# A change to a kernel

A Trainium2 kernel in raw Bass. Each change is traced through the code before it is run; then its result is given, and at the end why.

## The inputs

From the reference program:

~~~python
kernel_name = 'mk_gnn_resnorm_d1_gnn_r8_cb563f'
_drawn_inputs = setup_inputs
def setup_inputs(seed: int=0):
    np.random.seed(seed)
    _w = jnp.asarray
    def _rec_inputs():
        import jax
        import jax.numpy as jnp
        _gk = jax.random.key(seed)
        x = -0.0008691 + 1 * jax.random.normal(jax.random.fold_in(_gk, 1), (12500, 128), jnp.float32)
        _s = jax.random.randint(jax.random.fold_in(_gk, 2), (100000,), 0, 12500, jnp.int32)
        _d = jax.random.randint(jax.random.fold_in(_gk, 3), (100000,), 0, 12500, jnp.int32)
        _loop = jnp.arange(12500, dtype=jnp.int32)
        src = jnp.concatenate([_s, _d, _loop])
        dst = jnp.concatenate([_d, _s, _loop])
        _o = jnp.argsort(dst, stable=True)
        src = src[_o]
        dst = dst[_o]
        return (x, src, dst)
    x, src, dst = _rec_inputs()
    def _L0_gnn_setup():
        import jax, jax.numpy as jnp
        import numpy as np
        N_NODES = 1250
        N_EDGES = 80000
        D_IN = 128
        D_OUT = 128
        key = jax.random.key(seed)
        ks = jax.random.split(key, 8)
        x = jax.random.normal(ks[0], (N_NODES, D_IN), dtype=jnp.float32)
        edge_index = jax.random.randint(ks[1], (2, N_EDGES), 0, N_NODES, dtype=jnp.int64)
        batch = jnp.zeros((N_NODES,), dtype=jnp.int64)
        s_in = 1.0 / np.sqrt(D_IN)
        s_out = 1.0 / np.sqrt(D_OUT)
        W_lin = jax.random.uniform(ks[2], (D_OUT, D_IN), jnp.float32, -s_in, s_in)
        b_lin = jax.random.uniform(ks[3], (D_OUT,), jnp.float32, -s_in, s_in)
        W_gate = jax.random.uniform(ks[4], (1, D_IN), jnp.float32, -s_in, s_in)
        b_gate = jax.random.uniform(ks[5], (1,), jnp.float32, -s_in, s_in)
        W_out = jax.random.uniform(ks[6], (D_OUT, D_OUT), jnp.float32, -s_out, s_out)
        b_out = jax.random.uniform(ks[7], (D_OUT,), jnp.float32, -s_out, s_out)
        return {'x': x, 'edge_index': edge_index, 'batch': batch, 'W_lin': W_lin, 'b_lin': b_lin, 'W_gate': W_gate, 'b_gate': b_gate, 'W_out': W_out, 'b_out': b_out}
    _L0_gnn_all = _L0_gnn_setup()
    _L0_gnn_in = {k: v for k, v in _L0_gnn_all.items() if k in ('W_lin', 'b_lin', 'W_gate', 'b_gate', 'W_out', 'b_out')}
    del _L0_gnn_all
    return {'x': x, 'src': src, 'dst': dst, 'L0_gnn_W_lin': _L0_gnn_in['W_lin'], 'L0_gnn_b_lin': _L0_gnn_in['b_lin'], 'L0_gnn_W_gate': _L0_gnn_in['W_gate'], 'L0_gnn_b_gate': _L0_gnn_in['b_gate'], 'L0_gnn_W_out': _L0_gnn_in['W_out'], 'L0_gnn_b_out': _L0_gnn_in['b_out']}
def setup_inputs(seed=0):
    import zlib
    import numpy as np
    out = dict(_drawn_inputs(seed))
    spreads = {}
    factors = {}
    for name, (base, spread) in spreads.items():
        noise = np.random.default_rng([zlib.crc32(name.encode()), seed]).standard_normal(out[name].shape)
        drawn = base * np.exp(spread * noise) if base else spread * noise
        out[name] = jnp.asarray(drawn.astype(out[name].dtype))
    for name, factor in factors.items():
        out[name] = (out[name] * factor).astype(out[name].dtype)
    return out
~~~

## The kernel

This version passes the check below. Parts that the changes do not touch are left out, as marked.

~~~python
import numpy as np
import concourse.bass as bass
from concourse import mybir
from contextlib import ExitStack
F32 = mybir.dt.float32
BF16 = mybir.dt.bfloat16
I32 = mybir.dt.int32
ALU = mybir.AluOpType
ACT = mybir.ActivationFunctionType
AX = mybir.AxisListType
ENGINE = mybir.EngineType
P = 128
NODES, FEAT, EDGES = 12500, 128, 212500
BLOCKS = -(-NODES // P)
LAST_ROWS = NODES - (BLOCKS - 1) * P
DST_BITS, ROW_BITS, PLACE_BITS = 14, 14, 7
KEY_BASE = 0x40000000
DST_MASK, ROW_MASK, PLACE_MASK, BLOCK_MASK = (1 << DST_BITS) - 1, (1 << ROW_BITS) - 1, P - 1, 127
LAST_KEY = KEY_BASE | (BLOCKS * P - 1) << DST_BITS
LOG_COLS, LOG_ROWS = 8, 7
BIG = 7
LOG_BIG = LOG_COLS + LOG_ROWS
LOG_KEYS = LOG_BIG + 3
BCOLS = 1 << LOG_COLS
COLS = BIG * BCOLS
KEYS = P * COLS
HALF = COLS // 2
BANK = 512
PARTS = [(0, 4), (4, 7)]
LAG = 2
MAIN_COLS = 1656
REST_ROWS, REST_COLS = 14, 38
KEY_COLS = MAIN_COLS + REST_COLS
TAIL_ROWS = 16
T = 40
TILES = -(-EDGES // P)
CHUNKS = -(-TILES // T)
SLOTS = TILES + BLOCKS - 1
ROUNDS = -(-SLOTS // T)
RING = 5
WINDOW = 4
BATCH = 4
NB = T // BATCH
WIDTH = FEAT + 1
ROW = FEAT + 2
NODE_ROWS, NODE_COLS = 125, 100
TURN = 3
X_PARTS = 4
BATCHES = [(at, min(TURN, NODE_COLS - at)) for at in range(0, NODE_COLS, TURN)]
NEG = -1.0e30
FAR = 1.0e6
GB = 7
GROUPS = BLOCKS // GB
Z = 4
def check_shapes():
    assert P * MAIN_COLS + REST_ROWS * REST_COLS == EDGES and NODE_ROWS * NODE_COLS == NODES and EDGES < KEYS and EDGES % P
    assert CHUNKS * T * P < KEYS and (WINDOW - 1) * T >= BLOCKS - 1 and NODES < BLOCKS * P
    assert RING == WINDOW + 1 and SLOTS - 1 <= TILES - 1 + BLOCKS - 1
    assert KEY_COLS <= COLS and PARTS[1][0] * BCOLS <= MAIN_COLS and HALF == GB * FEAT and GB == 7
    assert BLOCKS % GB == 0 and GROUPS % 2 == 0
def tiles_of(c):
    return min(T, TILES - c * T)
def batches_of(n):
    return -(-min(T, SLOTS - n * T) // BATCH)
def last_use(c):
    slot = min(c * T + T - 1 + BLOCKS - 1, SLOTS - 1)
    return sum(batches_of(n) for n in range(slot // T)) + (slot % T) // BATCH + 1
def batches_upto(n):
    return sum(batches_of(m) for m in range(n))
def slots_upto(n):
    return batches_upto(n) * BATCH
def as_float(bits):
    return float(np.array([bits], np.uint32).view(np.float32)[0])
def graph_attention(nc, x, src, dst, w_lin, b_lin, w_gate, b_gate, w_out, b_out, out):
    check_shapes()
    with ExitStack() as ctx:
        def sb(name, shape, dt=F32):
            return ctx.enter_context(nc.sbuf_tensor(name, shape, dt))
        def sem(name):
            return ctx.enter_context(nc.semaphore(name))
        table = nc.dram_tensor("node_table", (NODES, ROW), F32).ap()
        skeys = nc.dram_tensor("sorted_keys", (1 + KEYS + TAIL_ROWS * P,), I32).ap()
# ... lines 83 to 85 left out
        part_i = rows_b.ap().bitcast(I32)
        nodes_sb = sb("nodes_sb", [P, NODE_COLS * FEAT])
        node_x = nodes_sb[0:NODE_ROWS, 0:NODE_COLS * FEAT].rearrange("p (n f) -> p n f", f=FEAT)
        sums = nodes_sb[:, 0:BLOCKS * WIDTH]
        ring = sb("ring", [P, RING * T * ROW])
        node_rows = ring[0:NODE_ROWS, 0:NODE_COLS * ROW].rearrange("p (n f) -> p n f", f=ROW)
        chunk_rows = [ring[:, k * T * ROW:(k + 1) * T * ROW].rearrange("p (t f) -> p t f", f=ROW) for k in range(RING)]
        early = {}
        early_at = NODE_COLS * ROW
        def early_sb(width, rows=P):
            start = early_at + sum(early.values())
            early[start] = width
            assert start + width <= RING * T * ROW
            return ring[0:rows, start:start + width]
        nodes_t = [early_sb(TURN * NODE_ROWS) for k in range(2)]
        bg = sb("bg", [1, 1])
        iota_i, iota_row = early_sb(P).bitcast(I32), sb("iota_row", [P, P])
        part_idx_i, part_idx = sb("part_idx_i", [P, 1], I32), sb("part_idx", [P, 1])
        ident = sb("ident", [P, P])
        ones = sb("ones", [P, P])
        bit_i = sb("bit_i", [P, LOG_ROWS + 1], I32)
        signs = sb("signs", [P, LOG_ROWS + 1])
        flips = sb("flips", [P, LOG_ROWS])
        wl_sb, wo_sb, wo_t = early_sb(P), early_sb(P), early_sb(P)
        bl_col = sb("bl_col", [P, 1])
        wcg = early_sb(FEAT + 1)
        out_bias = sb("out_bias", [P, P])
        row_bias = early_sb(TURN * WIDTH, 1).rearrange("p (n f) -> p n f", f=WIDTH)
        zero_key = sb("zero_key", [1, 1], I32)
        eps_col = sb("eps_col", [P, 1])
        k3 = [sb(f"k3_{k}", [T, 3, P], I32) for k in range(2)]
        node_f = sb("node_f", [T, 3, P])
        node_i = node_f.ap().bitcast(I32)
        dst_r, row_r = sb("dst_r", [T, P], I32), sb("row_r", [T, P], I32)
        prev_place_i, block_i = sb("prev_place_i", [T, 1], I32), sb("block_i", [T, 1], I32)
        dst_f, block_f = sb("dst_f", [T, P]), sb("block_f", [T, 1])
        row_f = [sb(f"row_f{k}", [T, P]) for k in range(WINDOW)]
# ... lines 123 to 149 left out
        def group_in(buf, at):
            return buf[:, at:at + GB * FEAT].rearrange("p (c f) -> p c f", f=FEAT)
        in_ring = T * ROW // (GB * FEAT)
        x_ring = [(c, k) for c in (CHUNKS - 5, CHUNKS - 4) for k in range(in_ring)]
        x_sort = [group_in(buf, k * HALF) for buf in (rows_a, rows_b) for k in range(2)]
        x_at = x_sort + [group_in(ring, c % RING * T * ROW + k * GB * FEAT) for c, k in x_ring]
        set_of = ([0] * len(x_sort) + [1] * in_ring + [2] * in_ring)[:GROUPS]
        assert len(x_at) >= GROUPS and set_of[-1] == 2
        mixed = [group_in(buf, k * HALF) for buf in (turn_a, turn_b) for k in range(2)]
        warm = sb("warm", [P, 1])
        inv_den = sb("inv_den", [P, BLOCKS])
        stats = sb("stats", [P, GB, 6])
        mean_var = [sb(f"mean_var{k}", [P, GB, 2]) for k in range(2)]
        std, inv_std, shift = ([sb(f"{name}{k}", [P, GB]) for k in range(2)] for name in ("std", "inv_std", "shift"))
        bank = [ctx.enter_context(nc.psum_tensor(f"bank{k}", [P, 512], F32)) for k in range(8)]
        gate_rows = bank[4][0:T, 0:P]
        tile_pen_ps, tile_max_ps = bank[6][0:1, 384:384 + T], bank[5][0:1, 128:128 + T]
        ended_ps = bank[5][:, 256:256 + T]
        carry_ps = bank[5][0:T, 192:193]
        prep_ps, rows_ps = bank[6][:, 0:T], bank[5][:, 320:320 + T]
        expo_ps, drop_ps = bank[7][:, 0:T], bank[7][:, T:2 * T]
        def tile_ps(slot):
            return bank[slot // 2][:, (slot % 2) * 256:(slot % 2) * 256 + WIDTH]
        src_loaded, dst_loaded, x_loaded, weights_loaded = sem("src_loaded"), sem("dst_loaded"), [sem(f"x_loaded{q}") for q in range(X_PARTS)], sem("weights_loaded")
        iotas_ready, consts_ready = sem("iotas_ready"), sem("consts_ready")
        nodes_turned, nodes_copied, nodes_mixed, rows_kept, ones_ready = (
            sem("nodes_turned"), sem("nodes_copied"), sem("nodes_mixed"), sem("rows_kept"), sem("ones_ready"))
        table_stored, keys_stored, zero_ready = sem("table_stored"), sem("keys_stored"), sem("zero_ready")
        wo_turned, wo_copied, wc_ready, wc_copied = sem("wo_turned"), sem("wo_copied"), sem("wc_ready"), sem("wc_copied")
        steps_done, turned, turn_copied = ([sem(f"{name}{g}") for g in range(2)] for name in ("steps_done", "turned", "turn_copied"))
        part_stored = [sem(f"part_stored{g}") for g in range(2)]
        sums_blank = sem("sums_blank")
        ends_ready, ended_summed, slots_placed = sem("ends_ready"), sem("ended_summed"), sem("slots_placed")
        rows_chosen, places_ready, drops_chosen, drops_ready = sem("rows_chosen"), sem("places_ready"), sem("drops_chosen"), sem("drops_ready")
        k3_loaded = [sem(f"k3_loaded{k}") for k in range(2)]
        k3_used = sem("k3_used")
        prep_done, prep_turned, prep_copied = sem("prep_done"), sem("prep_turned"), sem("prep_copied")
        rows_gathered = [sem(f"rows_gathered{k}") for k in range(RING)]
        gates_turned, run_max_done, tile_max_turned, carry_done, carry_turned = (
            sem("gates_turned"), sem("run_max_done"), sem("tile_max_turned"), sem("carry_done"), sem("carry_turned"))
        expo_done, expo_turned, weights_ready, rows_weighed = sem("expo_done"), sem("expo_turned"), sem("weights_ready"), sem("rows_weighed")
        spread_done, tiles_summed, sums_added = sem("spread_done"), sem("tiles_summed"), sem("sums_added")
        x_in, x_biased = [sem(f"x_in{k}") for k in range(3)], sem("x_biased")
        dens_ready, pooled_ready, resid_ready = sem("dens_ready"), sem("pooled_ready"), sem("resid_ready")
        var_ready, std_ready, norm_ready, out_ready = sem("var_ready"), sem("std_ready"), sem("norm_ready"), sem("out_ready")
        stored = sem("stored")
        to_cols, to_rows = {}, {}
        steps = LOG_COLS * (LOG_COLS - 1) // 2
# ... lines 198 to 205 left out
        def cols_of(g):
            return slice(PARTS[g][0] * BCOLS, PARTS[g][1] * BCOLS)
        def banks_of(k, back, g):
            lo, hi = PARTS[g][0] * BCOLS, PARTS[g][1] * BCOLS
            for n in range(2):
                at = lo + n * BANK
                yield bank[4 * back + 2 * g + n], at, min(BANK, hi - at), 4 * (k - LOG_COLS - 1) + 2 * back + n + 1
        def loop(engine, start, end):
            return nc.Fori(start, end, engines=[engine], hint_back_edge=True)
        block = ctx.enter_context(nc.Block())
        def group_of(a, g, parts):
            if parts == "whole":
                return a[bass.ds(g * GB * P, GB * P), :].rearrange("(c p) f -> p c f", p=P)
            if parts == "full":
                return a[g * GB * P:g * GB * P + (GB - 1) * P, :].rearrange("(c p) f -> p c f", p=P)
            return a[NODES - LAST_ROWS:NODES, :]
        @block.sync
        def _(sp):
            main, rest = slice(0, P * MAIN_COLS), slice(P * MAIN_COLS, EDGES)
            sp.dma_start(src_i[:, 0:MAIN_COLS], src[main].rearrange("(p n) -> p n", n=MAIN_COLS)).then_inc(src_loaded, 16)
            sp.dma_start(src_i[0:REST_ROWS, MAIN_COLS:KEY_COLS], src[rest].rearrange("(p n) -> p n", n=REST_COLS)).then_inc(src_loaded, 16)
            sp.dma_start(dst_i[:, 0:MAIN_COLS], dst[main].rearrange("(p n) -> p n", n=MAIN_COLS)).then_inc(dst_loaded, 16)
            sp.dma_start(dst_i[0:REST_ROWS, MAIN_COLS:KEY_COLS], dst[rest].rearrange("(p n) -> p n", n=REST_COLS)).then_inc(dst_loaded, 16)
            for q in range(X_PARTS):
                cols = slice(q * NODE_COLS // X_PARTS, (q + 1) * NODE_COLS // X_PARTS)
                sp.dma_start(node_x[:, cols, :], x.rearrange("(p n) f -> p n f", n=NODE_COLS)[:, cols, :]).then_inc(x_loaded[q], 16)
            sp.wait_ge(rows_kept, len(BATCHES))
            sp.wait_ge(ones_ready, 1)
            sp.dma_start(table.rearrange("(p n) f -> p n f", n=NODE_COLS), node_rows).then_inc(table_stored, 16)
            sp.wait_ge(zero_ready, 1)
            sp.dma_start(skeys[0:1].rearrange("(a n) -> a n", a=1), zero_key[:, :]).then_inc(keys_stored, 16)
            sp.dma_start(skeys[1 + KEYS:].rearrange("(p n) -> p n", n=P), iota_i[0:TAIL_ROWS, :]).then_inc(keys_stored, 16)
            def load_x(g):
                x_set = x_in[set_of[g]]
                if g == GROUPS - 1:
                    sp.dma_start(x_at[g][:, 0:GB - 1, :], group_of(x, g, "full")).then_inc(x_set, 16)
                    sp.dma_start(x_at[g][0:LAST_ROWS, GB - 1, :], group_of(x, g, "rest")).then_inc(x_set, 16)
                else:
                    sp.dma_start(x_at[g][:, :, :], group_of(x, g, "whole")).then_inc(x_set, 16)
            def store_keys(g):
                sp.wait_ge(steps_done[g], all_steps)
                lo, hi = PARTS[g]
                sp.dma_start(skeys[1 + lo * P * BCOLS:1 + hi * P * BCOLS].rearrange("(b p c) -> p b c", p=P, c=BCOLS),
                             rows_a.ap().bitcast(I32)[:, cols_of(g)].rearrange("p (b c) -> p b c", c=BCOLS)).then_inc(part_stored[g], 16)
            def load_chunk(c):
                for shift in range(3):
                    sp.dma_start(k3[c % 2][:, shift, :],
                                 skeys[c * T * P + shift:(c + 1) * T * P + shift].rearrange("(t n) -> t n", n=P)).then_inc(k3_loaded[c % 2], 16)
            store_keys(0)
            sp.wait_ge(keys_stored, 32)
            sp.wait_ge(part_stored[0], 16)
            load_chunk(0)
            store_keys(1)
            sp.wait_ge(part_stored[1], 16)
            for g in range(len(x_sort)):
                load_x(g)
            for c in range(1, CHUNKS):
                sp.wait_ge(k3_used, c)
                load_chunk(c)
            for g in range(len(x_sort), GROUPS):
                sp.wait_ge(tiles_summed, last_use(x_ring[g - len(x_sort)][0]))
                load_x(g)
            for g in range(GROUPS):
                sp.wait_ge(out_ready, g + 1)
                if g == GROUPS - 1:
                    sp.dma_start(group_of(out, g, "full"), x_at[g][:, 0:GB - 1, :]).then_inc(stored, 16)
                    sp.dma_start(group_of(out, g, "rest"), x_at[g][0:LAST_ROWS, GB - 1, :]).then_inc(stored, 16)
                else:
                    sp.dma_start(group_of(out, g, "whole"), x_at[g][:, :, :]).then_inc(stored, 16)
            sp.wait_ge(stored, 16 * (GROUPS + 1))
        @block.gpsimd
        def _(pool):
            pool.iota(iota_i[:, :], [[1, P]], base=0, channel_multiplier=0)
            pool.iota(part_idx_i[:, :], [[1, 1]], base=0, channel_multiplier=1)
            pool.drain().then_inc(iotas_ready, 1)
            pool.memset(node_rows[:, :, 0:1], 1.0).then_inc(ones_ready, 1)
            pool.wait_ge(table_stored, 16)
            pool.memset(sums, 0.0).then_inc(sums_blank, 1)
            for c in range(CHUNKS):
                pool.wait_ge(prep_copied, c + 1)
                if c >= RING:
                    pool.wait_ge(tiles_summed, last_use(c - RING))
                for t in range(tiles_of(c)):
                    pool.indirect_dma_start(out=chunk_rows[c % RING][:, t, :], out_offset=None, in_=table[:, :],
                                            in_offset=bass.IndirectOffsetOnAxis(ap=gather_at[c % 2][:, t:t + 1], axis=0)
                                            ).then_inc(rows_gathered[c % RING], 16)
            pool.wait_ge(weights_loaded, 16 * 6)
            for g in range(GROUPS):
                pool.wait_ge(x_in[set_of[g]], 16 * (set_of.count(set_of[g]) + (set_of[g] == 2)))
                pool.tensor_tensor(x_at[g], x_at[g], out_bias[:, :].unsqueeze(1).to_broadcast([P, GB, FEAT]), ALU.add).then_inc(x_biased, 1)
            pool.wait_ge(dens_ready, 1)
            for g in range(GROUPS):
                if g >= Z:
                    pool.wait_ge(out_ready, g - Z + 1)
                here = sums[:, g * GB * WIDTH:(g + 1) * GB * WIDTH].rearrange("p (c w) -> p c w", w=WIDTH)
                pool.tensor_tensor(mixed[g % Z], here[:, :, 1:WIDTH],
                                   inv_den[:, g * GB:(g + 1) * GB].unsqueeze(2).to_broadcast([P, GB, FEAT]),
                                   ALU.mult).then_inc(pooled_ready, 1)
                pool.wait_ge(pooled_ready, g + 1)
                pool.wait_ge(x_biased, g + 1)
                pool.tensor_tensor(mixed[g % Z], mixed[g % Z], x_at[g], ALU.add).then_inc(resid_ready, 1)
        @block.scalar
        def _(act):
            act.dma_start(wl_sb[:, :], w_lin).then_inc(weights_loaded, 16)
            act.dma_start(wo_sb[:, :], w_out).then_inc(weights_loaded, 16)
            act.dma_start(bl_col[:, :], b_lin.rearrange("(n a) -> n a", a=1)).then_inc(weights_loaded, 16)
            act.dma_start(wcg[:, FEAT:], w_gate.rearrange("a n -> n a")).then_inc(weights_loaded, 16)
            act.dma_start(bg[:, :], b_gate.rearrange("(a n) -> a n", a=1)).then_inc(weights_loaded, 16)
            act.dma_start(out_bias[:, :], b_out.rearrange("(a n) -> a n", a=1).partition_broadcast(P)).then_inc(weights_loaded, 16)
            act.wait_ge(wo_turned, 1)
            act.activation(wo_t[:, :], bank[4][:, 0:P], ACT.Copy).then_inc(wo_copied, 1)
            act.wait_ge(wc_ready, 1)
            act.activation(wcg[:, 0:FEAT], bank[5][:, 0:P], ACT.Copy).then_inc(wc_copied, 1)
            for c in range(TURN):
                act.activation(row_bias[:, c, 0:FEAT], bank[5][0:1, P:2 * P], ACT.Copy)
            act.wait_ge(weights_loaded, 16 * 6)
            act.activation(row_bias[:, :, FEAT], bg[:, 0:1].to_broadcast([1, TURN]), ACT.Copy)
            act.drain().then_inc(wc_copied, 1)
            def copy_nodes(b):
                at, n = BATCHES[b]
                act.wait_ge(nodes_turned, b + 1)
                if b >= 2:
                    act.wait_ge(nodes_mixed, b - 1)
                act.activation(nodes_t[b % 2][:, 0:n * NODE_ROWS], bank[b % 2][:, 0:n * NODE_ROWS], ACT.Copy).then_inc(nodes_copied, 1)
            def keep_rows(b):
                at, n = BATCHES[b]
                act.wait_ge(nodes_mixed, b + 1)
                act.activation(node_rows[:, at:at + n, 1:ROW],
                               bank[2 + b % 2][0:NODE_ROWS, 0:n * WIDTH].rearrange("p (n f) -> p n f", f=WIDTH), ACT.Copy).then_inc(rows_kept, 1)
            copy_nodes(0)
            for b in range(len(BATCHES)):
                if b + 1 < len(BATCHES):
                    copy_nodes(b + 1)
                keep_rows(b)
            for k, back, g, _ in turning:
                into = rows_a if back else turn_a
                for ps, at, n, filled in banks_of(k, back, g):
                    act.wait_ge(turned[g], filled)
                    act.activation(into[:, at:at + n], ps[:, 0:n], ACT.Copy).then_inc(turn_copied[g], 1)
            def copy_prep(c):
                act.wait_ge(prep_turned, c + 1)
                act.activation(gather_at[c % 2][:, :], prep_ps, ACT.Copy)
                act.activation(tile_pen[c % 2][:, :], tile_pen_ps, ACT.Copy)
                act.drain().then_inc(prep_copied, 1)
            def keep_drops(n):
                act.wait_ge(drops_chosen, n + 1)
                if n >= 2:
                    act.wait_ge(sums_added, slots_upto(n - 1) + 2 * BATCH)
                act.activation(drops[n % 2][:, :], drop_ps, ACT.Exp).then_inc(drops_ready, 1)
            def weigh(c):
                act.wait_ge(expo_turned, c + 1)
                act.activation(weights[c % 2][:, :], expo_ps, ACT.Exp).then_inc(weights_ready, 1)
                keep_drops(c)
                act.wait_ge(weights_ready, c + 1)
                for t in range(-(-tiles_of(c) // BATCH) * BATCH):
                    row = chunk_rows[c % RING][:, t, 0:WIDTH]
                    last = act.activation(row, row, ACT.Copy, scale=weights[c % 2][:, t:t + 1])
                    if t % BATCH == BATCH - 1:
                        last.then_inc(rows_weighed, 1)
# ... lines 365 to 372 left out
            def take_root(g):
                act.wait_ge(var_ready, g + 1)
                act.activation(std[g % 2][:, :], mean_var[g % 2][:, :, 1], ACT.Sqrt, bias=eps_col[:, 0:1]).then_inc(std_ready, 1)
            def normalise(g):
                act.wait_ge(norm_ready, g + 1)
                for c in range(GB):
                    act.activation(x_at[g][:, c, :], mixed[g % Z][:, c, :], ACT.Identity,
                                   scale=inv_std[g % 2][:, c:c + 1], bias=shift[g % 2][:, c:c + 1])
                act.drain().then_inc(out_ready, 1)
            take_root(0)
            for g in range(GROUPS):
                if g + 1 < GROUPS:
                    take_root(g + 1)
                normalise(g)
        @block.tensor
        def _(pe):
            pe.wait_ge(weights_loaded, 16 * 6)
            pe.wait_ge(consts_ready, 1)
            pe.nop(nofuse=True)
            pe.transpose(bank[4][:, 0:P], wo_sb[:, :], ident[:, :]).then_inc(wo_turned, 1)
            pe.wait_ge(wo_copied, 1)
            pe.matmul(bank[5][:, 0:P], lhsT=wl_sb[:, :], rhs=wo_t[:, :], start=True, stop=True)
            pe.matmul(bank[5][0:1, P:2 * P], lhsT=bl_col[:, :], rhs=wo_t[:, :], start=True, stop=True).then_inc(wc_ready, 1)
            def turn_nodes(b):
                at, n = BATCHES[b]
                if b >= 2:
                    pe.wait_ge(nodes_copied, b - 1)
                for q in range(X_PARTS):
                    if at <= q * NODE_COLS // X_PARTS < at + n:
                        pe.wait_ge(x_loaded[q], 16)
                for c in range(n):
                    last = pe.transpose(bank[b % 2][:, c * NODE_ROWS:(c + 1) * NODE_ROWS], node_x[:, at + c, :],
                                        ident[0:NODE_ROWS, 0:NODE_ROWS])
                last.then_inc(nodes_turned, 1)
            def mix_nodes(b):
                at, n = BATCHES[b]
                pe.wait_ge(nodes_copied, b + 1)
                if b >= 2:
                    pe.wait_ge(rows_kept, b - 1)
                pe.matmul(bank[2 + b % 2][0:NODE_ROWS, 0:n * WIDTH], lhsT=ones[0:1, 0:NODE_ROWS],
                          rhs=row_bias[:, 0:n, :].rearrange("p n f -> p (n f)"), start=True, stop=False)
                for c in range(n):
                    last = pe.matmul(bank[2 + b % 2][0:NODE_ROWS, c * WIDTH:(c + 1) * WIDTH],
                                     lhsT=nodes_t[b % 2][:, c * NODE_ROWS:(c + 1) * NODE_ROWS], rhs=wcg[:, :], start=False, stop=c == n - 1)
                last.then_inc(nodes_mixed, 1)
            pe.wait_ge(wc_copied, 1)
            turn_nodes(0)
            for b in range(len(BATCHES)):
                if b + 1 < len(BATCHES):
                    turn_nodes(b + 1)
                mix_nodes(b)
            pe.wait_ge(rows_kept, len(BATCHES))
            for k, back, g, steps in turning:
                if back:
                    from_ = (turn_a, turn_b)[min(k - LOG_COLS, LOG_ROWS) % 2]
                else:
                    from_ = (rows_a, rows_b)[max(0, k - LOG_BIG) % 2]
                pe.wait_ge(steps_done[g], steps)
                for ps, at, n, _ in banks_of(k, back, g):
                    for q in range(0, n, P):
                        last = pe.transpose(ps[:, q:q + P], from_[:, at + q:at + q + P], ident[:, :])
                    last.then_inc(turned[g], 1)
            def turn_prep(n):
                if n < CHUNKS:
                    pe.wait_ge(prep_done, n + 1)
                    if n > 0:
                        pe.wait_ge(prep_copied, n)
                    pe.nop(nofuse=True)
                    pe.transpose(prep_ps, dst_f[:, :], ident[0:T, 0:T])
                    pe.transpose(tile_pen_ps, pen_tile[n % 2][:, P - 1:P], ident[0:T, 0:T]).then_inc(prep_turned, 1)
                pe.wait_ge(ends_ready, n + 1)
                if n > 0:
                    pe.wait_ge(places_ready, n)
                pe.nop(nofuse=True)
                for k in range(WINDOW):
                    last = pe.matmul(ended_ps, lhsT=ones[0:T, :], rhs=ended[:, k, :], start=k == 0, stop=k == WINDOW - 1)
                last.then_inc(ended_summed, 1)
            def turn_softmax(c):
                pe.wait_ge(rows_gathered[c % RING], 16 * sum(tiles_of(d) for d in range(c % RING, c + 1, RING)))
                pe.nop(nofuse=True)
                pe.transpose(gate_rows, chunk_rows[c % RING][:, :, ROW - 1], ident[:, :]).then_inc(gates_turned, 1)
                pe.wait_ge(run_max_done, c + 1)
                pe.nop(nofuse=True)
                pe.transpose(tile_max_ps, run_max[:, P - 1:P], ident[0:T, 0:T]).then_inc(tile_max_turned, 1)
                pe.wait_ge(carry_done, c + 1)
                pe.nop(nofuse=True)
                pe.transpose(carry_ps, carry[0:1, 0:T], ident[0:1, 0:1]).then_inc(carry_turned, 1)
                pe.wait_ge(expo_done, c + 1)
# ... lines 461 to 465 left out
            def choose_rows(n):
                pe.wait_ge(slots_placed, n + 1)
                pe.nop(nofuse=True)
                for k in range(WINDOW):
                    last = pe.matmul(rows_ps, lhsT=row_f[k][:, :], rhs=chosen[n % 2][:, k, :], start=k == 0, stop=k == WINDOW - 1)
                last.then_inc(rows_chosen, 1)
            def choose_drops(n):
                if n < CHUNKS:
                    pe.wait_ge(weights_ready, n + 1)
                if n > 0:
                    pe.wait_ge(drops_ready, n)
                pe.nop(nofuse=True)
                for k in range(WINDOW):
                    last = pe.matmul(drop_ps, lhsT=drop_x[k][:, :], rhs=chosen[n % 2][:, k, :], start=k == 0, stop=k == WINDOW - 1)
                last.then_inc(drops_chosen, 1)
            def weighed_for(n, b):
                whole = sum(-(-tiles_of(c) // BATCH) for c in range(min(n, CHUNKS)))
                return whole + (min(b + 1, -(-tiles_of(n) // BATCH)) if n < CHUNKS else 0)
            def sum_slots(n):
                for b in range(batches_of(n)):
# ... lines 486 to 488 left out
                    if b % 2 == 0:
                        pe.nop(nofuse=True)
                        many = min(2, batches_of(n) - b) * BATCH
                        got = nc.values_load_multi_w_load_instructions(
                            pe_at[n % 2][0:1, b * BATCH:b * BATCH + many], engines=[mybir.EngineType.PE], min_val=0,
                            max_val=(RING * T - 1) * ROW, skip_runtime_bounds_check_because="a tile's place in the ring")[1]
                    for u in range(BATCH):
                        slot = (b % 2) * BATCH + u
                        last = pe.matmul(tile_ps(slot), lhsT=spread[:, slot, :], rhs=ring[:, bass.ds(got[slot], WIDTH)],
                                         start=True, stop=True)
                    last.then_inc(tiles_summed, 1)
            turn_prep(0)
# ... lines 501 to 507 left out
                if n + 1 < ROUNDS:
                    choose_rows(n + 1)
                sum_slots(n)
        @block.vector
        def _(dve):
            dve.memset(zero_key[:, :], 0).then_inc(zero_ready, 1)
            dve.memset(rows_a[:, :], as_float(LAST_KEY))
            dve.memset(ones[:, :], 1.0)
            dve.memset(eps_col[:, :], 1e-5)
            dve.memset(carry[:, :], NEG)
            dve.wait_ge(iotas_ready, 1)
            dve.tensor_copy(iota_row[:, :], iota_i[:, :])
            dve.tensor_copy(part_idx[:, :], part_idx_i[:, :])
            dve.memset(bit_i[:, 0:1], 1)
            dve.drain()
            dve.tensor_scalar(ident[:, :], iota_row[:, :], part_idx[:, 0:1], None, ALU.is_equal)
            dve.memset(ends[:, :], -FAR)
            for k in range(WINDOW):
                dve.memset(row_f[k][:, :], 0.0)
                dve.memset(drop_x[k][:, :], 0.0)
            for m in range(WINDOW):
                for k in range(WINDOW):
                    dve.tensor_scalar(window_at[:, m, k:k + 1], part_idx[0:T, :], float((k - m + WINDOW - 1) % WINDOW * T), None, ALU.add)
            dve.tensor_scalar(base_rows[:, :], iota_row[:, 0:T], float((WINDOW - 1) * T), float(P), ALU.add, ALU.mult)
            dve.tensor_scalar(base_cols[:, :], iota_row[0:1, 0:T], float((WINDOW - 1) * T), float(WIDTH), ALU.add, ALU.mult)
            for k in range(LOG_ROWS):
                dve.tensor_scalar(bit_i[:, k + 1:k + 2], part_idx_i[:, :], k, 1, ALU.logical_shift_right, ALU.bitwise_and)
            dve.drain()
            dve.tensor_scalar(signs[:, :], bit_i[:, :], 2.0, -1.0, ALU.mult, ALU.add)
            dve.drain().then_inc(consts_ready, 1)
            dve.tensor_tensor(flips[:, :], signs[:, 1:], signs[:, 0:LOG_ROWS], ALU.mult)
# ... lines 539 to 546 left out
            def prepare(c):
                k3c, par = k3[c % 2], c % 2
                dve.wait_ge(k3_loaded[par], 48 * (c // 2 + 1))
                own = k3c[:, 1, :]
                dve.tensor_scalar(node_i[:, :, :], k3c[:, :, :], DST_BITS, None, ALU.logical_shift_right)
                dve.tensor_scalar(dst_r[:, :], own, DST_MASK, None, ALU.bitwise_and)
                dve.tensor_scalar(row_r[:, :], own, DST_BITS, ROW_MASK, ALU.logical_shift_right, ALU.bitwise_and)
                dve.tensor_scalar(prev_place_i[:, :], k3c[:, 0, 0:1], DST_BITS, PLACE_MASK, ALU.logical_shift_right, ALU.bitwise_and)
# ... lines 555 to 572 left out
            def find_ended(n):
                if n >= CHUNKS:
                    dve.memset(ends[:, n % WINDOW:n % WINDOW + 1], FAR)
                    dve.drain()
                if n > 0:
                    dve.wait_ge(ended_summed, n)
                dve.scalar_tensor_tensor(ended[:, :, :], ends[:, :].unsqueeze(2).to_broadcast([T, WINDOW, T]), float(-n * T),
                                         iota_row[0:T, 0:T].unsqueeze(1).to_broadcast([T, WINDOW, T]), ALU.add, ALU.is_lt).then_inc(ends_ready, 1)
            def place_slots(n):
                first = (n - (WINDOW - 1)) % RING * T
# ... lines 583 to 596 left out
            def find_places(n):
                dve.wait_ge(rows_chosen, n + 1)
                dve.tensor_tensor(places[n % 2][:, :], rows_ps, slot_rows[n % 2][:, :], ALU.subtract)
                dve.drain().then_inc(places_ready, 1)
            rows, turns = (rows_a, rows_b), (turn_a, turn_b)
            done = [0, 0]
            def after_last(g):
                if done[g]:
                    dve.wait_ge(steps_done[g], done[g])
            def step_ends(g, ins):
                ins.then_inc(steps_done[g], 1)
                done[g] += 1
            def exchange_mirrored(g, a, b, k):
                va, vb = (v[:, cols_of(g)].rearrange("p (a t j) -> p a t j", t=2, j=1 << (k - 1)) for v in (a, b))
                after_last(g)
                dve.tensor_tensor(vb[:, :, 0, :], va[:, :, 0, :], va[:, :, 1, ::-1], ALU.min)
                step_ends(g, dve.tensor_tensor(vb[:, :, 1, :], va[:, :, 0, ::-1], va[:, :, 1, :], ALU.max))
            def exchange(g, a, b, s):
                va, vb = (v[:, cols_of(g)].rearrange("p (a t j) -> p a t j", t=2, j=1 << s) for v in (a, b))
                after_last(g)
                dve.tensor_tensor(vb[:, :, 0, :], va[:, :, 0, :], va[:, :, 1, :], ALU.min)
                step_ends(g, dve.tensor_tensor(vb[:, :, 1, :], va[:, :, 0, :], va[:, :, 1, :], ALU.max))
            def exchange_big(g, a, b, s):
                va, vb = (v[:, :].rearrange("p (b c) -> p b c", c=BCOLS) for v in (a, b))
                after_last(g)
                blocks = range(*PARTS[g])
                for n in blocks:
                    mate = n + (1 << s)
                    if not n >> s & 1 and mate < BIG:
                        dve.tensor_tensor(vb[:, n, :], va[:, n, :], va[:, mate, :], ALU.min)
                        ins = dve.tensor_tensor(vb[:, mate, :], va[:, n, :], va[:, mate, :], ALU.max)
                    elif not n >> s & 1:
                        ins = dve.tensor_copy(vb[:, n, :], va[:, n, :])
                step_ends(g, ins)
            def sign_of(k, n):
                return 1 if k == LOG_KEYS or n >> (k - LOG_BIG) & 1 else -1
# ... lines 633 to 647 left out
            def short_phases():
                n = 0
                for k in range(1, LOG_COLS):
                    for s in reversed(range(k)):
                        for g in range(2):
                            if s == k - 1:
                                exchange_mirrored(g, rows[n % 2], rows[1 - n % 2], k)
                            else:
                                exchange(g, rows[n % 2], rows[1 - n % 2], s)
                        n += 1
                assert n % 2 == 0
# ... lines 659 to 674 left out
            def by_turns(steps, lag):
                for n in range(len(steps) + lag):
                    if n < len(steps):
                        sort_step(0, *steps[n])
                    if n >= lag:
                        sort_step(1, *steps[n - lag])
            short_phases()
            def kinds(k, lengths):
                return [(k, kind, n) for kind, length in lengths for n in range(length)]
            def in_rows(k):
                return kinds(k, (("rows", LOG_COLS),)) + kinds(k + 1, (("signs", 1), ("big", max(0, k + 1 - LOG_BIG))))
# ... lines 686 to 711 left out
            assert done == [all_steps, all_steps]
            dve.wait_ge(sums_blank, 1)
            dve.drain().then_inc(sums_added, 2 * BATCH)
            def softmax(c):
# ... lines 716 to 738 left out
            def slot_values(n, b):
                many = min(2, batches_of(n) - b) * BATCH
                got = nc.values_load_multi_w_load_instructions(
                    dve_at[n % 2][0:1, b * BATCH:b * BATCH + many], engines=[mybir.EngineType.DVE],
                    min_val=0, max_val=(BLOCKS - 1) * WIDTH, skip_runtime_bounds_check_because="a block times the width")[1]
                return {b * BATCH + k: got[k] for k in range(many)}
            def spread_slot(n, t, slot):
                return dve.tensor_scalar(spread[:, slot, :], iota_row[:, :], places[n % 2][:, t:t + 1], None, ALU.is_equal)
            def add_slot(n, t, slot, at_col):
                here = sums[:, bass.ds(at_col, WIDTH)]
                dve.wait_ge(sums_added, slots_upto(n) + t + 2 * BATCH)
                dve.scalar_tensor_tensor(here, here, drops[n % 2][:, t:t + 1], tile_ps(slot), ALU.mult, ALU.add).then_inc(sums_added, 1)
            def add_slots(n, at, first_half):
                end = batches_of(n)
                for b in range(0, 2) if first_half else range(2, end + 2):
                    if b < end and b % 2 == 0:
                        dve.nop(nofuse=True)
                        at.update(slot_values(n, b))
                    if b >= 2:
# ... lines 758 to 769 left out
            for n in range(ROUNDS):
# ... lines 771 to 774 left out
                at = {}
                add_slots(n, at, True)
                if n < CHUNKS:
                    softmax(n)
                if n + 1 < ROUNDS:
                    place_slots(n + 1)
                if n < CHUNKS:
                    dve.wait_ge(weights_ready, n + 1)
                dve.wait_ge(drops_ready, n + 1)
                add_slots(n, at, False)
                if n + 1 < ROUNDS:
                    find_places(n + 1)
            dve.drain()
            dens = sums.rearrange("p (b w) -> p b w", w=WIDTH)[:, :, 0]
            dve.tensor_scalar(inv_den[:, :], dens, 1e-16, None, ALU.add)
            dve.drain()
            dve.reciprocal(inv_den[:, :], inv_den[:, :])
            dve.drain().then_inc(dens_ready, 1)
            def measure(g):
                for c in range(GB):
                    dve.bn_stats(stats[:, c, :], mixed[g % Z][:, c, :])
                dve.drain()
                for c in range(GB):
                    dve.bn_aggr(mean_var[g % 2][:, c, :], stats[:, c, :])
                dve.drain().then_inc(var_ready, 1)
            def scale_and_shift(g):
                dve.wait_ge(std_ready, g + 1)
                if g >= 2:
                    dve.wait_ge(out_ready, g - 1)
                dve.reciprocal(inv_std[g % 2][:, :], std[g % 2][:, :])
                dve.drain()
                dve.scalar_tensor_tensor(shift[g % 2][:, :], mean_var[g % 2][:, :, 0], -1.0, inv_std[g % 2][:, :], ALU.mult, ALU.mult)
                dve.drain().then_inc(norm_ready, 1)
# ... lines 808 to 813 left out
_INS = ['x', 'src', 'dst', 'L0_gnn_W_lin', 'L0_gnn_b_lin', 'L0_gnn_W_gate', 'L0_gnn_b_gate', 'L0_gnn_W_out', 'L0_gnn_b_out']
def kernel(**inputs):
    import concourse.bacc as bacc
    from concourse.bass_utils import run_bass_kernel_spmd as run
    nc = bacc.Bacc("TRN2", target_bir_lowering=False, num_devices=1)
    arrays, args = {}, []
    for name in _INS:
        a = np.ascontiguousarray(inputs[name])
        arrays[f"in_{name}"] = a
        args.append(nc.dram_tensor(f"in_{name}", a.shape, mybir.dt.from_np(a.dtype), kind="ExternalInput").ap())
    out = nc.dram_tensor("out_0", (NODES, FEAT), F32, kind="ExternalOutput").ap()
# ... lines 825 to 828 left out
~~~

## The check

Each version is built for the chip and then run in the instruction-level simulator with its race detector on. The run must end, and the outputs must be finite and agree with the reference within bounds. A version can fail by a data race, a semaphore race, a deadlock, NaN or inf, wrong values, a read of memory that it has not written, or a refusal by the build. The simulator fills memory that was never written with NaN and refuses most reads of bytes that still belong to an earlier tile.

## Change 1, to the kernel above

~~~diff
--- before.py
+++ after.py
@@ -45,10 +45,11 @@
 ROW = FEAT + 2
 NODE_ROWS, NODE_COLS = 125, 100
 TURN = 3
-X_PARTS = 4
+X_PARTS = 10
 BATCHES = [(at, min(TURN, NODE_COLS - at)) for at in range(0, NODE_COLS, TURN)]
 NEG = -1.0e30
 FAR = 1.0e6
+TINY = 1e-16
 GB = 7
 GROUPS = BLOCKS // GB
 Z = 4
@@ -98,7 +99,7 @@
             assert start + width <= RING * T * ROW
             return ring[0:rows, start:start + width]
         nodes_t = [early_sb(TURN * NODE_ROWS) for k in range(2)]
-        bg = sb("bg", [1, 1])
+        bg = sb("bg", [P, 1])
         iota_i, iota_row = early_sb(P).bitcast(I32), sb("iota_row", [P, P])
         part_idx_i, part_idx = sb("part_idx_i", [P, 1], I32), sb("part_idx", [P, 1])
         ident = sb("ident", [P, P])
@@ -110,7 +111,8 @@
         bl_col = sb("bl_col", [P, 1])
         wcg = early_sb(FEAT + 1)
         out_bias = sb("out_bias", [P, P])
-        row_bias = early_sb(TURN * WIDTH, 1).rearrange("p (n f) -> p n f", f=WIDTH)
+        mix_bias = early_sb(P)
+        blank_row = early_sb(WIDTH)
         zero_key = sb("zero_key", [1, 1], I32)
         eps_col = sb("eps_col", [P, 1])
         k3 = [sb(f"k3_{k}", [T, 3, P], I32) for k in range(2)]
@@ -171,6 +173,7 @@
         def tile_ps(slot):
             return bank[slot // 2][:, (slot % 2) * 256:(slot % 2) * 256 + WIDTH]
         src_loaded, dst_loaded, x_loaded, weights_loaded = sem("src_loaded"), sem("dst_loaded"), [sem(f"x_loaded{q}") for q in range(X_PARTS)], sem("weights_loaded")
+        mixers_loaded, blank_row_ready, bias_ready, gates_ready, bias_added, mix_bias_done = sem("mixers_loaded"), sem("blank_row_ready"), sem("bias_ready"), sem("gates_ready"), sem("bias_added"), sem("mix_bias_done")
         iotas_ready, consts_ready = sem("iotas_ready"), sem("consts_ready")
         nodes_turned, nodes_copied, nodes_mixed, rows_kept, ones_ready = (
             sem("nodes_turned"), sem("nodes_copied"), sem("nodes_mixed"), sem("rows_kept"), sem("ones_ready"))
@@ -229,7 +232,7 @@
             for q in range(X_PARTS):
                 cols = slice(q * NODE_COLS // X_PARTS, (q + 1) * NODE_COLS // X_PARTS)
                 sp.dma_start(node_x[:, cols, :], x.rearrange("(p n) f -> p n f", n=NODE_COLS)[:, cols, :]).then_inc(x_loaded[q], 16)
-            sp.wait_ge(rows_kept, len(BATCHES))
+            sp.wait_ge(gates_ready, 1)
             sp.wait_ge(ones_ready, 1)
             sp.dma_start(table.rearrange("(p n) f -> p n f", n=NODE_COLS), node_rows).then_inc(table_stored, 16)
             sp.wait_ge(zero_ready, 1)
@@ -280,7 +283,12 @@
             pool.drain().then_inc(iotas_ready, 1)
             pool.memset(node_rows[:, :, 0:1], 1.0).then_inc(ones_ready, 1)
             pool.wait_ge(table_stored, 16)
-            pool.memset(sums, 0.0).then_inc(sums_blank, 1)
+            pool.wait_ge(blank_row_ready, 2)
+            pool.tensor_copy(sums.rearrange("p (b w) -> p b w", w=WIDTH),
+                             blank_row[:, :].unsqueeze(1).to_broadcast([P, BLOCKS, WIDTH])).then_inc(sums_blank, 1)
+            pool.wait_ge(weights_loaded, 16 * 4)
+            pool.wait_ge(bias_ready, 1)
+            pool.tensor_tensor(out_bias[:, :], out_bias[:, :], mix_bias[:, :], ALU.add).then_inc(bias_added, 1)
             for c in range(CHUNKS):
                 pool.wait_ge(prep_copied, c + 1)
                 if c >= RING:
@@ -289,7 +297,7 @@
                     pool.indirect_dma_start(out=chunk_rows[c % RING][:, t, :], out_offset=None, in_=table[:, :],
                                             in_offset=bass.IndirectOffsetOnAxis(ap=gather_at[c % 2][:, t:t + 1], axis=0)
                                             ).then_inc(rows_gathered[c % RING], 16)
-            pool.wait_ge(weights_loaded, 16 * 6)
+            pool.wait_ge(bias_added, 1)
             for g in range(GROUPS):
                 pool.wait_ge(x_in[set_of[g]], 16 * (set_of.count(set_of[g]) + (set_of[g] == 2)))
                 pool.tensor_tensor(x_at[g], x_at[g], out_bias[:, :].unsqueeze(1).to_broadcast([P, GB, FEAT]), ALU.add).then_inc(x_biased, 1)
@@ -306,21 +314,16 @@
                 pool.tensor_tensor(mixed[g % Z], mixed[g % Z], x_at[g], ALU.add).then_inc(resid_ready, 1)
         @block.scalar
         def _(act):
-            act.dma_start(wl_sb[:, :], w_lin).then_inc(weights_loaded, 16)
-            act.dma_start(wo_sb[:, :], w_out).then_inc(weights_loaded, 16)
+            act.dma_start(wl_sb[:, :], w_lin).then_inc(mixers_loaded, 16)
+            act.dma_start(wo_sb[:, :], w_out).then_inc(mixers_loaded, 16)
             act.dma_start(bl_col[:, :], b_lin.rearrange("(n a) -> n a", a=1)).then_inc(weights_loaded, 16)
             act.dma_start(wcg[:, FEAT:], w_gate.rearrange("a n -> n a")).then_inc(weights_loaded, 16)
-            act.dma_start(bg[:, :], b_gate.rearrange("(a n) -> a n", a=1)).then_inc(weights_loaded, 16)
+            act.dma_start(bg[:, :], b_gate.rearrange("(a n) -> a n", a=1).partition_broadcast(P)).then_inc(weights_loaded, 16)
             act.dma_start(out_bias[:, :], b_out.rearrange("(a n) -> a n", a=1).partition_broadcast(P)).then_inc(weights_loaded, 16)
             act.wait_ge(wo_turned, 1)
             act.activation(wo_t[:, :], bank[4][:, 0:P], ACT.Copy).then_inc(wo_copied, 1)
             act.wait_ge(wc_ready, 1)
             act.activation(wcg[:, 0:FEAT], bank[5][:, 0:P], ACT.Copy).then_inc(wc_copied, 1)
-            for c in range(TURN):
-                act.activation(row_bias[:, c, 0:FEAT], bank[5][0:1, P:2 * P], ACT.Copy)
-            act.wait_ge(weights_loaded, 16 * 6)
-            act.activation(row_bias[:, :, FEAT], bg[:, 0:1].to_broadcast([1, TURN]), ACT.Copy)
-            act.drain().then_inc(wc_copied, 1)
             def copy_nodes(b):
                 at, n = BATCHES[b]
                 act.wait_ge(nodes_turned, b + 1)
@@ -337,6 +340,13 @@
                 if b + 1 < len(BATCHES):
                     copy_nodes(b + 1)
                 keep_rows(b)
+            act.wait_ge(rows_kept, len(BATCHES))
+            act.wait_ge(weights_loaded, 16 * 4)
+            act.activation(node_rows[:, :, ROW - 1], node_rows[:, :, ROW - 1], ACT.Identity,
+                           bias=bg[0:NODE_ROWS, 0:1]).then_inc(gates_ready, 1)
+            act.wait_ge(mix_bias_done, 1)
+            act.activation(blank_row[:, 1:WIDTH], bank[5][:, P:2 * P], ACT.Copy, scale=-TINY).then_inc(blank_row_ready, 1)
+            act.activation(mix_bias[:, :], bank[5][:, P:2 * P], ACT.Copy).then_inc(bias_ready, 1)
             for k, back, g, _ in turning:
                 into = rows_a if back else turn_a
                 for ps, at, n, filled in banks_of(k, back, g):
@@ -386,13 +396,12 @@
                 normalise(g)
         @block.tensor
         def _(pe):
-            pe.wait_ge(weights_loaded, 16 * 6)
+            pe.wait_ge(mixers_loaded, 16 * 2)
             pe.wait_ge(consts_ready, 1)
             pe.nop(nofuse=True)
             pe.transpose(bank[4][:, 0:P], wo_sb[:, :], ident[:, :]).then_inc(wo_turned, 1)
             pe.wait_ge(wo_copied, 1)
-            pe.matmul(bank[5][:, 0:P], lhsT=wl_sb[:, :], rhs=wo_t[:, :], start=True, stop=True)
-            pe.matmul(bank[5][0:1, P:2 * P], lhsT=bl_col[:, :], rhs=wo_t[:, :], start=True, stop=True).then_inc(wc_ready, 1)
+            pe.matmul(bank[5][:, 0:P], lhsT=wl_sb[:, :], rhs=wo_t[:, :], start=True, stop=True).then_inc(wc_ready, 1)
             def turn_nodes(b):
                 at, n = BATCHES[b]
                 if b >= 2:
@@ -409,19 +418,20 @@
                 pe.wait_ge(nodes_copied, b + 1)
                 if b >= 2:
                     pe.wait_ge(rows_kept, b - 1)
-                pe.matmul(bank[2 + b % 2][0:NODE_ROWS, 0:n * WIDTH], lhsT=ones[0:1, 0:NODE_ROWS],
-                          rhs=row_bias[:, 0:n, :].rearrange("p n f -> p (n f)"), start=True, stop=False)
                 for c in range(n):
                     last = pe.matmul(bank[2 + b % 2][0:NODE_ROWS, c * WIDTH:(c + 1) * WIDTH],
-                                     lhsT=nodes_t[b % 2][:, c * NODE_ROWS:(c + 1) * NODE_ROWS], rhs=wcg[:, :], start=False, stop=c == n - 1)
+                                     lhsT=nodes_t[b % 2][:, c * NODE_ROWS:(c + 1) * NODE_ROWS], rhs=wcg[:, :], start=True, stop=True)
                 last.then_inc(nodes_mixed, 1)
             pe.wait_ge(wc_copied, 1)
+            pe.wait_ge(weights_loaded, 16 * 4)
             turn_nodes(0)
             for b in range(len(BATCHES)):
                 if b + 1 < len(BATCHES):
                     turn_nodes(b + 1)
                 mix_nodes(b)
+            pe.matmul(bank[5][:, P:2 * P], lhsT=bl_col[:, 0:1].to_broadcast([P, P]), rhs=wo_t[:, :], start=True, stop=True).then_inc(mix_bias_done, 1)
             pe.wait_ge(rows_kept, len(BATCHES))
+            pe.wait_ge(bias_ready, 1)
             for k, back, g, steps in turning:
                 if back:
                     from_ = (turn_a, turn_b)[min(k - LOG_COLS, LOG_ROWS) % 2]
@@ -514,6 +524,7 @@
             dve.memset(rows_a[:, :], as_float(LAST_KEY))
             dve.memset(ones[:, :], 1.0)
             dve.memset(eps_col[:, :], 1e-5)
+            dve.memset(blank_row[:, 0:1], TINY).then_inc(blank_row_ready, 1)
             dve.memset(carry[:, :], NEG)
             dve.wait_ge(iotas_ready, 1)
             dve.tensor_copy(iota_row[:, :], iota_i[:, :])
@@ -786,9 +797,7 @@
                     find_places(n + 1)
             dve.drain()
             dens = sums.rearrange("p (b w) -> p b w", w=WIDTH)[:, :, 0]
-            dve.tensor_scalar(inv_den[:, :], dens, 1e-16, None, ALU.add)
-            dve.drain()
-            dve.reciprocal(inv_den[:, :], inv_den[:, :])
+            dve.reciprocal(inv_den[:, :], dens)
             dve.drain().then_inc(dens_ready, 1)
             def measure(g):
                 for c in range(GB):
~~~

### Trace

1. The hunks, in order.
- `X_PARTS` 4 to 10: ten `x_loaded` semaphores, slices of 10 columns. `TINY` added.
- `bg` becomes [P, 1].
- `row_bias` is removed; `mix_bias` [128,128] and `blank_row` [128,129] are carved from `ring` by `early_sb`.
- Six new semaphores.
- SP: the table store waits `gates_ready` 1 instead of `rows_kept` 34.
- Pool: `sums` is filled from `blank_row`; `out_bias += mix_bias` increments `bias_added`.
- Pool: the wait before `x_at += out_bias` becomes `bias_added`.
- ACT: `wl_sb`, `wo_sb` increment `mixers_loaded`; `bg` is broadcast; the `row_bias` copies, a `weights_loaded` wait and the second `wc_copied` increment go.
- ACT: gate bias added in place on `node_rows[:, :, 129]`; two reads of `bank[5][:, 128:256]`.
- PE: first wait is `mixers_loaded` 32; the one-row bias matmul goes.
- PE: `mix_nodes` matmuls are all `start=True`; a `weights_loaded` 64 wait; a new matmul into `bank[5][:, 128:256]`; a `bias_ready` wait.
- DVE: `blank_row[:, 0:1] = TINY`; reciprocal straight from `dens`.

2. Space. `early_at` = 13000. Widths: 375, 375, 128, 128, 128, 128, 129, 128, 129 = 1648, end 14648 ≤ 26000, so the assert holds. The keys of `early` are distinct starts. `mix_bias` is columns 14391 to 14518, `blank_row` 14519 to 14647; ring slot 2 spans 10400 to 15599, so chunk 2's gathers overwrite both. Semaphores grow by 12, with about 60 before, against the 256 on the core, of which some are reserved.

3. DMA counts. `mixers_loaded` has two DMAs, waited at 32. `weights_loaded` has four (`bl_col`, `wcg[:, FEAT:]`, `bg`, `out_bias`), waited at 64 by PE, ACT and Pool. All are full totals, so no partial count meets them.

4. `x_loaded`. Part q starts at 10q. Batch b covers 3b to 3b+2. b=0 waits q=0; b=3 (9..11) holds 10 and waits q=1; b=6 (18..20) waits q=2; b=10 (30..32) q=3; b=30 (90..92) q=9; b=33 (column 99) has no wait, and q=9 was met earlier. Each part is waited for before its first column is read.

5. `wc_copied`. Before, two increments by ACT in order and PE waited for 1; now one increment. `mix_nodes` reads `wcg[:, 0:128]` (closed by `pe.wait_ge(wc_copied, 1)`) and `wcg[:, 128]` (closed by `weights_loaded` 64, placed before `turn_nodes(0)`).

6. `mix_nodes` flags. Three matmuls go to columns 0, 129 and 258 of one bank, each with start and stop. The Trainium skill, "PSUM — Partial Sum Buffer", states that a first matmul clears bits, not data, so earlier columns keep their values; nothing accumulates later. `keep_rows` reads only the `n * WIDTH` written columns.

7. Gate bias. `act.wait_ge(rows_kept, 34)` orders the in-place activation behind all `keep_rows` writes on the same engine; `bg` is covered by `weights_loaded` 64. Bias is [125,1] on partitions 0 to 124, matching the operand. SP stores after `gates_ready` and `ones_ready`, so the table holds complete rows.

8. New matmul into `bank[5][:, 128:256]`. Does it collide with the ACT read of `bank[5][:, 0:128]`? PE passed `wc_copied` 1, attached to that read. ACT at this time reads banks 2 and 3. `bl_col` and `wo_t` were waited for. `lhsT` is [128,128] with column step 0; the Trainium skill, "TensorE: Matmul & The Clock Gate", allows column steps from −1023 to 1024 for the fast load, which fp32 does not use anyway. No printed line shows the builder's handling of it. Each output row is `b_lin · W_out^T`, on all 128 partitions.

9. ACT reads of bank 5. Both follow `mix_bias_done`. PE next writes bank 5 in `turning` with back=1, g=0 (`bank[4 + n]`), after `pe.wait_ge(bias_ready, 1)`. `bias_ready` rides on the second activation only. Is the first read complete too? The PSUM page states that ScalarE's queue is strict FIFO, and the second instruction reads the same bank after the first; the removal of overlap rests on that.

10. `blank_row`. DVE writes column 0, ACT columns 1 to 128; each increments `blank_row_ready` once. Pool waits for 2, the total, so both writes are in. Two engines increment, but only the full value is waited on. All 129 columns are written on 128 partitions.

11. `sums` fill. It overlays `nodes_sb`, which PE reads in `turn_nodes`. Pool waits `table_stored`, behind `gates_ready`, `rows_kept` 34, `nodes_mixed` 34, `nodes_copied` 34, `nodes_turned` 34. DVE starts on `sums` after `sums_blank`.

12. `out_bias += mix_bias`. Waits `weights_loaded` 64 and `bias_ready` precede it; the reader waits `bias_added`. Both operands are SBUF, legal on GpSimd.

13. Overwrite of slot 2 by gathers. Chunk 2 tile t covers 10400+130t: t=30 is 14300 to 14429, t=31 and 32 reach 14689, so these hit `mix_bias` and `blank_row`. What orders Pool's reads before these DMAs? The gathers wait `prep_copied` 3.
- `blank_row`: read carries `sums_blank`. DVE waits `sums_blank` after the sort. `prep_copied` 3 needs `prep_done` 3 from `prepare(2)`, whose call is left out; chunks 0 may come earlier, but the rounds loop stands after that wait, so the chain plausibly closes.
- `mix_bias`: the read carries `bias_added`. The only wait on it is `pool.wait_ge(bias_added, 1)`, placed after the whole `for c in range(CHUNKS)` loop. No other engine waits on it. Pool's waits inside the loop (`prep_copied` from c = 1 on, `tiles_summed` for c ≥ 5) come from chains that start at `sums_blank`, incremented by the instruction before the add, not by the add.

14. Does Pool's program order close it? The Trainium skill, "GPSIMD Engine Reference", states that consecutive Pool instructions are no barrier between Q7 cores: completion gates what waits on the semaphore and does not hold back the next Pool instruction, and descriptor generation runs on one pair of cores, which move on after their own share. The DMA engines then write all 128 partitions of columns 14391 to 14518 with no semaphore from the add. The read of `mix_bias` and the chunk 2 write are therefore unordered by any printed line. In the old code, Pool's only early access to that region was the `iota_i` write, followed by a drain and consumers on other engines; `row_bias` was read by PE, closed by `rows_kept`. This Pool read of an early region is new. In time the gap is long, since the add finishes well before chunk 2.

15. Deadlock? PE's matmul precedes its waits; ACT's waits on `rows_kept` and `mix_bias_done` depend only on earlier PE work. Pool's `blank_row_ready` and `bias_ready` come from ACT before `turning`. No cycle forms.

16. Values. Old: pooled = Σw(h+b)/(Σw+ε). New: column 0 starts at ε, the rest at −εb, so (Σwh − εb)/(Σw+ε) + b, the same quantity. `add_slot` scales `here` by `drops`; every node has a self loop, so its denominator is positive. Padding rows 84 to 126 of block 97 keep TINY times the drops; if a drop there is 0 the reciprocal gives inf. The drop values come from `softmax`, which is left out; `drop_x` starts at 0, giving exp(0) = 1.

17. Weighing. Counts, space and values hold. The unordered pair in steps 13 and 14 (Pool read of `mix_bias`, gather write of chunk 2) exists on every schedule and ranks first; a possible inf in padding rows comes later and rests on unseen lines; a build refusal of the step-0 `lhsT` is unshown. The forecast is a data race.

Verdict before the run: it fails with a data race (chance of passing: 42 in 100).

### Result

The version failed with a data race.

~~~text
RaceCondition: Single-core race (core 0)
WRITE(ring) without proper synchronization with prior op READ(ring) which is Pool instruction #10, but this WRITE is only synchronized with Pool instructions through #9. The current op is SDMA packets on SWDGE queue 0 (qPoolDynamic) engines 0,1,2,3,4,5,6,7,8,9,10,11,12,13,14,15 (#110 on engine 0).
Prior Instruction I-312 :  PL TensorTensor wait:S[bias_ready]>=1 out=[dt.float32@out_bias_set:[[128, 128], [1, 128]]] in=[dt.float32@out_bias_set:[[128, 128], [1, 128]], dt.float32@ring_set+14391:[[26000, 128], [1, 128]]] op=AluOpType.add  update:S[bias_added]++1
Current Instruction I-648 :  PL DMACopy out=[dt.float32@ring_set+14300:[[26000, 128], [1, 130]]] in=[dt.float32@node_table_set:[[130, 12500], [1, 130]], dt.int32@gather_at0_set+30:[[40, 128], [1, 1]], R[Pool_last_index_646]] queue=qPoolDynamic mode=Copy oob_is_err=True cce_op=AluOpType.bypass single_packet=False ant_dge_precooked=False  update:S[rows_gathered2]+=16
~~~

## Trying a fix

Steps 13 and 14 found it: Pool instruction #10 (I-312) reads `ring` from 14391; I-648, chunk 2's gather at 14300, is ordered only through #9. `bias_added` must be waited on before gathering. The `blank_row` read, #9, is covered; moving the existing wait suffices.

~~~diff
--- before.py
+++ after.py
@@ -290,4 +290,5 @@
             pool.wait_ge(bias_ready, 1)
             pool.tensor_tensor(out_bias[:, :], out_bias[:, :], mix_bias[:, :], ALU.add).then_inc(bias_added, 1)
+            pool.wait_ge(bias_added, 1)
             for c in range(CHUNKS):
                 pool.wait_ge(prep_copied, c + 1)
@@ -298,5 +299,4 @@
                                             in_offset=bass.IndirectOffsetOnAxis(ap=gather_at[c % 2][:, t:t + 1], axis=0)
                                             ).then_inc(rows_gathered[c % RING], 16)
-            pool.wait_ge(bias_added, 1)
             for g in range(GROUPS):
                 pool.wait_ge(x_in[set_of[g]], 16 * (set_of.count(set_of[g]) + (set_of[g] == 2)))
~~~

Pool now waits for its own add to complete before it issues any gather, so both tiles that overwrite `mix_bias` follow the read. The later `x_at` additions remain behind the same wait. It needs only the preceding add, so it adds no deadlock, and no count or space changes. The remaining risk is the values: a zero drop on padding rows could still give inf, though scaling column 0 and the feature columns together likely preserves them. Chance of passing: 87 in 100.

The patched version passed the check.

The pass confirms that waiting for the add removes the reported race, and no inf failed the check; the patched version was not run on a chip. The patch is a cure. It gives up overlap of the add with chunks 0 and 1, whose gathers do not touch `mix_bias`. That #9 is the `blank_row` read is likely, not printed, and the new wait also stands between that read and the gathers.

## Why change 1 failed

Program order on Pool does not put an earlier Pool read before a later DMA write. Step 14 gives the rule: completion gates what waits on the instruction's semaphore and does not hold back the next Pool instruction. Before the change Pool read no scratch there, so no such wait was needed.

On a chip two chunks of gathers lie between, so harm would need at least a badly lagging core.

The trace in hindsight. Steps 13 and 14 decided it, with the right pair and columns. Step 2 is false in "about 60 before": the printed lines declare 72 semaphores, 84 after the change, still under the 256 on the core, of which some are reserved. Step 13's closing of `blank_row` rested on left-out calls; the message's "through #9" likely supports it. Step 16 rested on the left-out `softmax`, and its "same quantity" is exact only where the drops are 1: `add_slot` multiplies the starting ε and −εb by `drops` too, so ε becomes ε times the drops. Step 15 names only ACT for `blank_row_ready`; one of its two increments comes from DVE, as step 10 says, whose memset stands before DVE's first wait, so no cycle forms. The patched version keeps the step-0 `lhsT`, the direct reciprocal and the single `bias_ready` wait of step 9. So the build accepts that operand, no inf fails the check and the detector accepts that wait; none of this is settled for the chip.

To carry over. When a change adds an engine's read of scratch that overlays a buffer later filled by DMAs, even DMAs that the same engine issues, check that a wait on that read's own semaphore, or on that of a later compute instruction or drain of its engine, direct or through a chain, or an explicit drain where the same engine issues the DMA, precedes the first overlapping DMA. A chain from the instruction before the read does not cover it.
